# A change to a kernel

A Trainium2 kernel in raw Bass. Each change is traced through the code before it is run; then its result is given, and at the end why.

## The inputs

From the reference program:

~~~python
kernel_name = 'mk_hybrid_d1_jaxref_r8_a5a37f'
~~~

The reference program's inputs, by name, type and shape:

~~~text
L0_attn_a_x: float32 [4, 1024, 128]
L0_attn_a_cos: float32 [256, 128]
L0_attn_a_sin: float32 [256, 128]
L0_attn_a_Wq: float32 [128, 1024]
L0_attn_a_Wk: float32 [128, 3072]
L0_attn_a_Wv: float32 [128, 3072]
L0_attn_a_Wb: float32 [128, 24]
L0_attn_a_Wa: float32 [128, 8]
L0_attn_a_A_log: float32 [8]
L0_attn_a_dt_bias: float32 [8]
L0_attn_a_conv_q: float32 [1024, 4]
L0_attn_a_conv_k: float32 [3072, 4]
L0_attn_a_conv_v: float32 [3072, 4]
L0_attn_a_Wg: float32 [128, 1024]
L0_attn_a_rms_weight: float32 [128]
L0_attn_a_Wo: float32 [1024, 128]
L0_attn_b_ln_g: float32 [128]
L0_attn_b_ln_b: float32 [128]
L0_attn_b_Wx: float32 [128, 128]
L0_attn_b_Ww: float32 [128, 128]
L0_attn_b_bw: float32 [128]
L0_attn_b_Wk: float32 [128, 128]
L0_attn_b_Wv: float32 [128, 128]
L0_attn_b_Wr: float32 [128, 128]
L0_attn_b_Wo: float32 [128, 128]
L0_ffn_router_W: float32 [128, 15]
L0_ffn_router_b: float32 [15]
L0_ffn_sW1: float32 [128, 128]
L0_ffn_sb1: float32 [128]
L0_ffn_sW2: float32 [128, 128]
L0_ffn_sb2: float32 [128]
L0_ffn_eW1: float32 [15, 128, 128]
L0_ffn_eb1: float32 [15, 128]
L0_ffn_eW2: float32 [15, 128, 128]
L0_ffn_eb2: float32 [15, 128]
~~~

## The kernel

This version passes the check below. Parts that the changes do not touch are left out, as marked.

~~~python
import math
from contextlib import ExitStack
import numpy as np
import concourse.bass as bass
from concourse import mybir
F32 = mybir.dt.float32
BF16 = mybir.dt.bfloat16
ALU = mybir.AluOpType
ACT = mybir.ActivationFunctionType
AX = mybir.AxisListType
B, T, D = 4, 1024, 128
NTOK = B * T
NH, NHH, TAPS = 8, 3, 4
# ... lines 14 to 21 left out
TILE = 512
NT = NTOK // TILE
E_N, TOPK = 15, 3
# ... lines 25 to 58 left out
def need(eng, sem, n):
    if n >= 0:
        eng.wait_ge(sem, n + 1)
def prologue(nc, g, fetch):
    NC = T // TC
    QB = NTOK // 128 // B
    with ExitStack() as ctx:
        new_sem = semaphores(nc, ctx)
        sb = lambda n, s: ctx.enter_context(nc.sbuf_tensor("p_" + n, s, F32))
# ... lines 68 to 77 left out
        DEEP = 4
        gm = sb("gm", [128, DEEP, NC, TC])
        ex = g.ex
        pair = [ctx.enter_context(nc.psum_tensor(f"p_pair{i}", [128, 2, TILE], F32)) for i in range(2)]
# ... lines 82 to 89 left out
        raw_mm, x_ev, hat_mm, xn_ev, ga_mm = (sem(n) for n in ("raw_mm", "x_ready", "hat_mm", "xn_ready", "ga_mm"))
# ... lines 91 to 100 left out
        def _(sp):
            src = d["x"].rearrange("b t d -> (b t) d").rearrange("(j p) d -> p j d", p=128)
            sp.dma_start(g.ident[:, :], d["c_ident"]).then_inc(ld_id, 16)
# ... lines 104 to 134 left out
        def _(pe):
            def turn(dst, src, q, sem):
                for a in range(2):
                    for k in range(4):
                        last = nc.tensor.transpose(dst[:, a, 128 * k:128 * k + 128], src[:, QB * q + 4 * a + k, :], g.ident[:, :])
# ... lines 140 to 144 left out
            def hat(q):
                pe.wait_ge(hat_ev, q + 1)
                need(pe, xn_ev, 2 * q - 1)
                turn(HAT, xh, q, hat_mm)
            def gates(q):
                pe.wait_ge(xn_ev, 2 * q + 2)
# ... lines 151 to 161 left out
            gates(0)
            hat(2)
            gates(1)
            gates(2)
            hat(3)
            gates(3)
# ... lines 168 to 172 left out
            for h in range(NH):
                pe.wait_ge(gm_ev, h + 1)
                need(pe, ex_ev, h - 2)
                for a in range(2):
                    last = nc.tensor.matmul(GE[h % 2][:, a, :], after_bd[:, :], gm[:, h % DEEP, 16 * a:16 * (a + 1), :], start=True, stop=True)
                last.then_inc(ge_mm, 1)
        @block.scalar
        def _(act):
            def keep_x(q):
                for a in range(2):
                    act.wait_ge(raw_mm, 2 * q + a + 1)
                    nc.scalar.activation(g.xT[:, q, TILE * a:TILE * (a + 1)], RAW[:, a, :], ACT.Copy).then_inc(x_ev, 1)
            def square(q):
                act.wait_ge(cent_ev, q + 1)
                for j in range(QB * q, QB * (q + 1)):
                    last = nc.scalar.activation(sq[:, j, :], xh[:, j, :], ACT.Square, accum_out=var[:, j:j + 1])
                last.then_inc(sq_ev, 1)
            def keep_xn(q):
                for a in range(2):
                    act.wait_ge(hat_mm, 2 * q + a + 1)
                    nc.scalar.activation(g.xn[:, q, PAD + TILE * a:PAD + TILE * (a + 1)], HAT[:, a, :], ACT.Copy).then_inc(xn_ev, 1)
            for q in range(B):
                square(q)
                keep_x(q)
                if q >= 2:
                    keep_xn(q - 2)
            keep_xn(B - 2)
            keep_xn(B - 1)
            act.wait_ge(min_ev, 1)
            nc.scalar.activation(e[:, :, :], e[:, :, :], ACT.Exp).then_inc(e_ev, 1)
            act.wait_ge(w_in, 16 * 7)
            nc.scalar.activation(small[:, 2, :], small[:, 1, :], ACT.Exp).then_inc(al_ev, 1)
# ... lines 205 to 211 left out
            nc.scalar.activation(gx[:, :, :], GD[:, :, :], ACT.Exp).then_inc(gx_ev, 1)
            for h in range(NH):
                act.wait_ge(ge_mm, h + 1)
                nc.scalar.activation(ex[:, h, :], GE[h % 2][:, :, :].rearrange("p a x -> p (a x)"), ACT.Exp).then_inc(ex_ev, 1)
# ... lines 216 to 232 left out
        def _(dve):
# ... lines 234 to 265 left out
            bias = small[:, 0, :].unsqueeze(2).broadcast_to([128, NH, NC])
            nc.vector.tensor_tensor(z[:, :, :], GA[:, :, NHH * NH:32].rearrange("p c h -> p h c"), bias, ALU.add).then_inc(z_ev, 1)
# ... lines 268 to 291 left out
            def sums(h):
                if h == NH:
                    return
                need(dve, ge_mm, h - DEEP)
                nc.vector.tensor_tensor(gm[:, h % DEEP, :, :], gt[:, h, :].unsqueeze(2).broadcast_to([128, NC, TC]), upto, ALU.mult).then_inc(gm_ev, 1)
            dve.wait_ge(gt_ev, 1)
            for h in range(DEEP - 1):
                sums(h)
            for h in range(NH):
# ... lines 301 to 303 left out
                if h + DEEP - 1 < NH:
                    sums(h + DEEP - 1)
def delta_attention(nc, g):
# ... lines 307 to 313 left out
    with ExitStack() as ctx:
        new_sem = semaphores(nc, ctx)
        sb = lambda n, s, dt=F32: ctx.enter_context(nc.sbuf_tensor(n, s, dt))
# ... lines 317 to 354 left out
        S, Sg = two("S", [128, B, 128]), sb("Sg", [128, B, 128])
# ... lines 356 to 361 left out
        PP, TG = [pb(f"PP{i}", [128, TILE]) for i in range(2)], pb("TG", [128, U, 128])
        ZW, RA, RB, SD = pb("ZW", [128, U, 64]), pb("RA", [128, B, 128]), pb("RB", [128, B, 128]), pb("SD", [128, TILE])
# ... lines 364 to 901 left out
        def _(pe):
# ... lines 903 to 994 left out
            def ktr(N, hf):
# ... lines 996 to 1004 left out
                for u in units_of(hf):
                    last = nc.tensor.transpose(TG[:, u, :], kq[N % 2][:, u, :], g.ident[:, :])
# ... lines 1007 to 1011 left out
                    need(pe, ap_ev[hf], N - 1)
                else:
                    need(pe, kr_ev[hf], N)
                    need(pe, ksum_ev[hf], N)
                for u in units_of(hf):
                    last = mm(gram_bank(N, hf)[0:R, u % HU, :], kq[N % 2][:, u, 0:R], kq[N % 2][:, u, :], start=True, stop=True)
                last.then_inc(gram_mm[hf], 1)
            def vtr(N, hf):
                if not live(N):
                    return
                need(pe, vsilu_ev, N)
                need(pe, ap_ev[hf], last_of(N + BACK - 1))
                need(pe, vr_ev[hf], N - 1)
                for u in units_of(hf):
                    last = nc.tensor.transpose(TG[0:R, u, :], vt[:, u, :], g.ident[:, :])
                last.then_inc(vtr_mm[hf], 1)
            def zm(N):
                if not live(N):
                    return
                pe.wait_ge(ld_da[N % 2], 3 * uses(N))
                need(pe, yev_ev, N - 1)
                for u in range(U):
                    last = mm(ZW[0:64, u, :], apkB[N % 2][:, u, :], Dd[N % 2][:, u, :], start=True, stop=True)
                last.then_inc(zm_mm, 1)
            def wm(N):
                if not live(N):
                    return
                need(pe, zev_ev, N)
                pe.wait_ge(ld_y[N % 2], 3 * uses(N))
                for u in range(U):
                    last = mm(ZW[0:64, u, :], Zt[:, u, :], Yf[N % 2][:, u, BLK:R], start=True, stop=True)
                last.then_inc(wm_mm, 1)
            def m3(N):
                if not live(N):
                    return
                need(pe, w12_ev, N)
                for u in range(U):
                    last = mm(ZW[0:32, u, 32:64], Zt[:, u, 0:32], Yf[N % 2][:, u, 64:96], start=True, stop=True)
                last.then_inc(m3_mm, 1)
            def ot(N):
                if not live(N):
                    return
                need(pe, osb_ev, N)
                for cc in range(NCC):
                    last = nc.tensor.transpose(ot_ps[:, cc * 128:(cc + 1) * 128], osb[:, cc, :], g.ident[:, :])
                last.then_inc(ot_mm, 1)
            def out(N):
                if not live(N):
                    return
                need(pe, og_ev, N)
                mm(SD[:, 0:256], wo[N // KSTEPS % 2][:, :], og[:, :], start=True, stop=True).then_inc(out_mm, 1)
            for f in range(NF):
                r, c = f - BACK - 1, f - BACK
                v_tile(c, 0)
                v_tile(c, 1)
                ktr(f - 1, 1)
                ks(r, 0)
                ktr(f - 1, 0)
                zm(c)
                ot(r - 1)
                w_(r, 0)
                v_tile(c, 2)
                out(r - 1)
                gate_tile(c)
                sr(r, 0)
                k_tile(f, 1)
                o_(r, 0)
                k_tile(f, 0)
                wm(c)
                ks(r, 1)
                gram(f - 1, 0)
                k_tile(f, 2)
                w_(r, 1)
                gram(f - 1, 1)
                k_tile(f, 3)
                o_(r, 1)
                m3(c)
                vtr(c, 1)
                vtr(c, 0)
                sr(r, 1)
# ... lines 1092 to 1097 stand in the diff
        sb = lambda n, s: ctx.enter_context(nc.sbuf_tensor(tag + n, s, F32))
        pb = lambda n: ctx.enter_context(nc.psum_tensor(tag + n, [128, TILE], F32))
        sem = lambda n: new_sem(tag + n)
        per_e = lambda n: [sem(f"{n}{e}") for e in range(NE)]
        w1, w2 = sb("w1", [128, NE, 128]), sb("w2", [128, NE, 128])
        b1, b2 = sb("b1", [128, NE]), sb("b2", [NE, 128])
        rw, rb = sb("rw", [128, E_N]), sb("rb", [128, E_N])
        rows = sb("rows", [128, 2, 4, 128])
        sq = sb("sq", [128, 4, 128])
        nm, var, rs = (sb(n, [128, 2, 4]) for n in ("nm", "var", "rs"))
        mhalf = sb("mhalf", [128, 4])
        xo = sb("xo", [128, 2, 4, 128])
        lg = sb("lg", [128, 4, NE])
        mx, den = sb("mx", [128, 4]), sb("den", [128, 4])
        p20, m20 = sb("p20", [128, 4, 20]), sb("m20", [128, 4, 20])
        top = sb("top", [128, 4, 8])
        held = sb("held", [128, 2])
# ... lines 1115 to 1121 stand in the diff
        py = [pb(f"py{i}") for i in range(2)]
        pl, pt, pr = pb("pl"), pb("pt"), pb("pr")
        turn_bank = lambda n: (py[1] if n == 1 else pr)[:, :].rearrange("p (a d) -> p a d", a=4)
        rows_mm, sum_ev, mean_ev, cent_ev, sq_ev, ve_ev, rs_ev, hat_ev, hat_mm, xn_ev, mhalf_ev = (
            sem(n) for n in ("rows_mm", "row_sum", "row_mean", "centred", "squared", "var_eps", "root", "normed", "hat_mm", "xn_ready", "mhalf"))
        st_mm, st_ev, stored = sem("store_mm"), sem("store_rows"), [sem(f"stored{i}") for i in range(2)]
        h_mm, relu, hs_ev, y_mm = (per_e(n) for n in ("h_mm", "relu", "scaled_h", "y_mm"))
        lg_mm, bias_ev, mx_ev, sub_ev, exp_ev, den_ev, rden_ev, p_ev, top_ev, topf_ev, m_ev, cw_ev, ct_mm, ct_ev, acc_ev = (
            sem(n) for n in ("logit_mm", "biased", "max_ready", "sub_ready", "exp_ready", "den_ready", "rden_ready", "p_ready",
                             "top_ready", "top3_ready", "match_ready", "cw_ready", "ct_mm", "cwt_ready", "acc_ready"))
        zeroed, router_in, w1_in, w2_in, gates_out = (sem(n) for n in ("zeroed", "router_in", "w1_in", "w2_in", "gates_out"))
        gates_in = [[sem(f"gates_in{p}_{k}") for k in range(len(GROUPS))] for p in range(2)]
        block = ctx.enter_context(nc.Block())
        d = g.dram
        x_of = lambda i: g.xT[:, i // 2, TILE * (i % 2):TILE * (i % 2 + 1)]
        xn_of = lambda i: g.xn[:, i // 2, PAD + TILE * (i % 2):PAD + TILE * (i % 2 + 1)]
        @block.sync
        def _(sp):
            sp.dma_start(rw[:, :], d["router_W"], allow_slow_non_contiguous=True).then_inc(router_in, 16)
            sp.dma_start(rb[:, :], d["router_b"].partition_broadcast(128)).then_inc(router_in, 16)
            sp.dma_start(w1[:, 0:E_N, :], d["eW1"].rearrange("e d h -> d e h")).then_inc(w1_in, 16)
            sp.dma_start(w1[:, E_N, :], d["sW1"]).then_inc(w1_in, 16)
            sp.dma_start(b1[:, 0:E_N], d["eb1"].rearrange("e h -> h e"), allow_slow_non_contiguous=True).then_inc(w1_in, 16)
            sp.dma_start(b1[:, E_N:NE], d["sb1"].unsqueeze(1), allow_slow_non_contiguous=True).then_inc(w1_in, 16)
            sp.dma_start(w2[:, 0:E_N, :], d["eW2"].rearrange("e d h -> d e h")).then_inc(w2_in, 16)
            sp.dma_start(w2[:, E_N, :], d["sW2"]).then_inc(w2_in, 16)
            sp.dma_start(b2[0:E_N, :], d["eb2"]).then_inc(w2_in, 16)
            sp.dma_start(b2[E_N:NE, :], d["sb2"].unsqueeze(0)).then_inc(w2_in, 16)
            for n in range(NT):
                sp.wait_ge(ct_ev, n + 1)
                sp.dma_start(gates_d[n % 2], cwt[n % 2][0:E_N, :]).then_inc(gates_out, 16)
                sp.wait_ge(gates_out, 16 * (n + 1))
                need(sp, hs_ev[E_N - 1], n - 2)
                for k, (a, b) in enumerate(GROUPS):
                    sp.dma_start(gates[n % 2][:, a:b, :], gates_d[n % 2, a:b].partition_broadcast(128)).then_inc(gates_in[n % 2][k], 16)
        @block.tensor
        def _(pe):
            mm = nc.tensor.matmul
            def rows_of(n):
                if n >= NT:
# ... lines 1162 to 1167 stand in the diff
            def hat(n):
                if n >= NT:
                    return
                pe.wait_ge(hat_ev, n + 1)
                for a in range(4):
                    end = nc.tensor.transpose(turn_bank(n)[:, a, :], rows[:, n % 2, a, :], g.ident[:, :])
                end.then_inc(hat_mm, 1)
            def r_lg(n):
                if n == 0:
                    pe.wait_ge(router_in, 32)
                pe.wait_ge(xn_ev, n + 1)
                need(pe, bias_ev, n - 1)
                for a in range(4):
                    end = mm(pt[:, a * NE:a * NE + E_N], xn_of(n)[:, a * 128:(a + 1) * 128], rw[:, :], start=True, stop=True)
                end.then_inc(lg_mm, 1)
            def store_turn(n):
                pe.wait_ge(acc_ev, n + 1)
                pe.wait_ge(xn_ev, min(n + 3, NT))
                need(pe, st_ev, n - 1)
                for a in range(4):
                    end = nc.tensor.transpose(turn_bank(0)[:, a, :], x_of(n)[:, a * 128:(a + 1) * 128], g.ident[:, :])
                end.then_inc(st_mm, 1)
            def r_ct(n):
                pe.wait_ge(cw_ev, n + 1)
                need(pe, ct_ev, n - 1)
                for a in range(4):
                    end = nc.tensor.transpose(pl[0:NE, a * 128:(a + 1) * 128], cw[:, a, :], g.ident[:, :])
# ... lines 1195 to 1201 stand in the diff
                if e >= WIDE:
                    pe.wait_ge(relu[e - WIDE], n + 1)
                else:
                    need(pe, relu[NE + e - WIDE], n - 1)
                mm(ph[(n * NE + e) % WIDE][:, :], w1[:, e, :], xn_of(n), start=True, stop=True).then_inc(h_mm[e], 1)
            rows_of(0)
            rows_of(1)
            hat(0)
# ... lines 1210 to 1225 stand in the diff
                        rows_of(n + 2)
                    if e == 11:
                        hat(n + 2)
                    if n + 1 < NT:
                        if e == 0:
                            r_lg(n + 1)
                        if e == 7:
                            r_ct(n + 1)
                    if last and n and e == 14:
                        store_turn(n - 1)
            if last:
                store_turn(NT - 1)
        @block.scalar
        def _(act):
            def square(n):
                if n >= NT:
                    return
                act.wait_ge(cent_ev, n + 1)
                need(act, sq_ev, n - 1)
                for a in range(4):
                    end = nc.scalar.activation(sq[:, a, :], rows[:, n % 2, a, :], ACT.Square, accum_out=var[:, n % 2, a:a + 1])
                end.then_inc(sq_ev, 1)
            def keep_xn(n):
                if n >= NT:
                    return
                act.wait_ge(hat_mm, n + 1)
                nc.scalar.activation(xn_of(n).rearrange("p (a d) -> p a d", a=4), turn_bank(n), ACT.Copy).then_inc(xn_ev, 1)
            def keep_out(n):
                act.wait_ge(st_mm, n + 1)
                if n >= 2:
                    act.wait_ge(stored[n % 2], 16 * (n // 2))
                nc.scalar.activation(xo[:, n % 2, :, :], turn_bank(0), ACT.Copy).then_inc(st_ev, 1)
                act.wait_ge(st_ev, n + 1)
                dst = d["out"].rearrange("b t d -> (b t) d")[TILE * n:TILE * (n + 1), :].rearrange("(a p) d -> p a d", p=128)
                nc.scalar.dma_start(dst, xo[:, n % 2, :, :]).then_inc(stored[n % 2], 16)
# ... lines 1261 to 1266 stand in the diff
            keep_xn(1)
            r_exp(0)
            act.wait_ge(w1_in, 64)
# ... lines 1270 to 1290 stand in the diff
        @block.gpsimd
        def _(pool):
            nc.gpsimd.memset(mhalf[:, :], -0.5).then_inc(mhalf_ev, 1)
            pool.wait_ge(mhalf_ev, 1)
            for n in range(NT):
                pool.wait_ge(ve_ev, n + 1)
                need(pool, hat_ev, n - 2)
                nc.gpsimd.tensor_tensor(rs[:, n % 2, :], var[:, n % 2, :], mhalf[:, :], ALU.pow).then_inc(rs_ev, 1)
        @block.vector
        def _(dve):
            spread = lambda t, n: t[:, n % 2, :].unsqueeze(2).broadcast_to([128, 4, 128])
            def centre(n):
                if n >= NT:
                    return
                dve.wait_ge(rows_mm, n + 1)
                need(dve, mean_ev, n - 2)
                nc.vector.tensor_reduce(nm[:, n % 2, :], turn_bank(n), AX.X, ALU.add).then_inc(sum_ev, 1)
                dve.wait_ge(sum_ev, n + 1)
                nc.vector.tensor_scalar(nm[:, n % 2, :], nm[:, n % 2, :], -1.0 / D, None, ALU.mult).then_inc(mean_ev, 1)
                dve.wait_ge(mean_ev, n + 1)
                need(dve, hat_mm, n - 2)
                nc.vector.tensor_tensor(rows[:, n % 2, :, :], turn_bank(n), spread(nm, n), ALU.add).then_inc(cent_ev, 1)
            def var_eps(n):
                if n >= NT:
                    return
                dve.wait_ge(sq_ev, n + 1)
                nc.vector.tensor_scalar(var[:, n % 2, :], var[:, n % 2, :], 1.0 / D, 1e-5, ALU.mult, ALU.add).then_inc(ve_ev, 1)
            def norm(n):
                if n >= NT:
                    return
                dve.wait_ge(rs_ev, n + 1)
                nc.vector.tensor_tensor(rows[:, n % 2, :, :], rows[:, n % 2, :, :], spread(rs, n), ALU.mult).then_inc(hat_ev, 1)
            def r_sub(n):
                dve.wait_ge(lg_mm, n + 1)
                if n == 0:
                    dve.wait_ge(router_in, 32)
                need(dve, p_ev, n - 1)
                v = lg[:, :, 0:E_N]
                nc.vector.tensor_tensor(v, pt[:, 0:4 * NE].rearrange("p (a e) -> p a e", e=NE)[:, :, 0:E_N], rb[:, :].unsqueeze(1).broadcast_to([128, 4, E_N]), ALU.add).then_inc(bias_ev, 1)
                dve.wait_ge(bias_ev, n + 1)
                nc.vector.tensor_reduce(mx[:, :], v, AX.X, ALU.max).then_inc(mx_ev, 1)
                dve.wait_ge(mx_ev, n + 1)
                nc.vector.tensor_tensor(v, v, mx[:, :].unsqueeze(2).broadcast_to([128, 4, E_N]), ALU.subtract).then_inc(sub_ev, 1)
            def r_top(n):
                dve.wait_ge(exp_ev, n + 1)
                nc.vector.tensor_reduce(den[:, :], lg[:, :, 0:E_N], AX.X, ALU.add).then_inc(den_ev, 1)
                dve.wait_ge(den_ev, n + 1)
                nc.vector.reciprocal(den[:, :], den[:, :]).then_inc(rden_ev, 1)
                dve.wait_ge(rden_ev, n + 1)
                nc.vector.tensor_tensor(p20[:, :, 0:E_N], lg[:, :, 0:E_N], den[:, :].unsqueeze(2).broadcast_to([128, 4, E_N]), ALU.mult).then_inc(p_ev, 1)
                dve.wait_ge(p_ev, n + 1)
                nc.vector.memset(held[:, 0:1], 0.0)
                for a in range(4):
                    end = nc.vector.max(top[:, a, :], p20[:, a, :])
                end.then_inc(top_ev, 1)
                dve.wait_ge(top_ev, n + 1)
                nc.vector.memset(top[:, :, TOPK:8], -1.0).then_inc(topf_ev, 1)
                dve.wait_ge(topf_ev, n + 1)
                nc.vector.memset(held[:, 1:2], 0.0)
                for a in range(4):
                    end = nc.vector.match_replace(m20[:, a, :], top[:, a, :], p20[:, a, :], -2.0)
                end.then_inc(m_ev, 1)
                dve.wait_ge(m_ev, n + 1)
                need(dve, ct_mm, n - 1)
                nc.vector.scalar_tensor_tensor(cw[:, :, 0:E_N], m20[:, :, 0:E_N], -1.5, p20[:, :, 0:E_N], ALU.is_lt, ALU.mult).then_inc(cw_ev, 1)
            def r_cwt(n):
                dve.wait_ge(ct_mm, n + 1)
                need(dve, y_mm[0], n - 2)
                if n >= 2:
                    dve.wait_ge(gates_out, 16 * (n - 1))
                nc.vector.tensor_copy(cwt[n % 2][:, :], pl[0:NE, :]).then_inc(ct_ev, 1)
            nc.vector.memset(p20[:, :, :], -1.0)
            nc.vector.memset(cw[:, :, :], 1.0).then_inc(zeroed, 1)
            dve.wait_ge(zeroed, 1)
            centre(0)
            centre(1)
            var_eps(0)
            norm(0)
            var_eps(1)
            norm(1)
            r_sub(0)
            r_top(0)
            def add(n):
                dve.wait_ge(y_mm[NE - 1], n + 1)
                nc.vector.tensor_tensor(x_of(n), py[n % 2][:, :], x_of(n), ALU.add).then_inc(acc_ev, 1)
            r_cwt(0)
            for n in range(NT):
                for e in range(NE):
                    if n and e == 2:
                        add(n - 1)
                    dve.wait_ge(relu[e], n + 1)
                    if e >= DEEP:
                        dve.wait_ge(y_mm[e - DEEP], n + 1)
                    else:
                        need(dve, y_mm[NE + e - DEEP], n - 1)
# ... lines 1386 to 1394 stand in the diff
                        var_eps(n + 2)
                    if e == 10:
                        norm(n + 2)
                    if n + 1 < NT:
                        if e == 2:
                            r_sub(n + 1)
                        if e == 5:
                            r_top(n + 1)
                        if e == 8:
                            r_cwt(n + 1)
            add(NT - 1)
def decay_attention(nc, g):
    NG = NTOK // 128
    NGB = NG // B
    LV = 7
    MASKED, W = 7, 64
    with ExitStack() as ctx:
        new_sem = semaphores(nc, ctx)
        sb = lambda n, s: ctx.enter_context(nc.sbuf_tensor("b_" + n, s, F32))
        sem = lambda n: new_sem("b_" + n)
        w = sb("w", [128, 6, 128])
        bw, neg_bw = sb("bw", [128, 1]), sb("neg_bw", [128, 1])
        gain = sb("gain", [128, 2])
        masks = sb("masks", [128, MASKED, W])
        bmask = sb("bmask", [128, 128])
        F, rF, kB = (sb(n, [128, NTOK]) for n in ("F", "rF", "kB"))
        V = sb("V", [128, NG, 128])
        Pc = sb("Pc", [128, NG, 2, W])
        loaded, gain_in = sem("loaded"), sem("gain_in")
        d = g.dram
        loads = [(w[:, i, :], d["b_" + n]) for i, n in enumerate(("Wx", "Ww", "Wk", "Wv", "Wr", "Wo"))] + [
            (bw[:, :], d["b_bw"].unsqueeze(1)), (masks[:, :, :].rearrange("p a b -> p (a b)"), d["c_bmasks"]), (bmask[:, :], d["c_bdiag"])]
        def fetch(sp):
            sp.dma_start(gain[:, 0:1], d["b_ln_g"].unsqueeze(1)).then_inc(gain_in, 16)
            sp.dma_start(gain[:, 1:2], d["b_ln_b"].unsqueeze(1)).then_inc(gain_in, 16)
            for dst, src in loads:
                sp.dma_start(dst, src).then_inc(loaded, 16)
        rows, sq = sb("rows", [128, 2, 4, 128]), sb("sq", [128, 4, 128])
        nm, var, rs = (sb(n, [128, 2, 4]) for n in ("nm", "var", "rs"))
        mhalf = sb("mhalf", [128, 4])
        P = sb("P", [128, NG, 2, 128])
        kBr = sb("kBr", [128, NG, 128])
        z1 = sb("z1", [128, 2, TILE])
        S = sb("S", [128, 2, B, 128])
        uS = sb("uS", [128, 2, B, 128])
        oT = sb("oT", [128, 2, B, 128])
        pair = [ctx.enter_context(nc.psum_tensor(f"b_pair{i}", [128, 2, TILE], F32)) for i in range(4)]
        bank = [pair[i // 2][:, i % 2, :] for i in range(8)]
        mm = nc.tensor.matmul
        zx, zx_ev, z_mm, f_ev, k_mm, k_ev, r_mm, r_ev, v_mm, v_ev, nb_ev = (
            sem(n) for n in ("zx", "zx_ready", "z_mm", "f_ready", "k_mm", "k_ready", "r_mm", "r_ready", "v_mm", "v_ready", "neg_bias"))
        p_mm, p_ev, far_ev, up_ev, t_ev, cleared, spread_ev = (
            sem(n) for n in ("p_mm", "p_ready", "far_ready", "up_ready", "rk_updated", "p_cleared", "p_spread"))
        kt_mm, kt_ev, u_mm, u_ev, s_ev, a_mm, o_ev, y_mm, y_ev, z_ev = (
            sem(n) for n in ("kt_mm", "kt_ready", "u_mm", "u_ready", "s_ready", "a_mm", "o_ready", "y_mm", "y_ready", "s_zero"))
        NEAR = MASKED * B
        FAR = [(l, b) for l in range(MASKED, LV + 1) for b in range(B)]
        NP = NEAR + len(FAR)
        pair_of = lambda n: 3 if n < 2 * B else n % 4
        before = {n: max((m for m in range(n) if pair_of(m) == pair_of(n)), default=None) for n in range(NP)}
        far_no = {key: NEAR + i for i, key in enumerate(FAR)}
        rows_mm, sum_ev, mean_ev, cent_ev, sq_ev, ve_ev, rs_ev, hat_ev, hat_mm, xn_ev, mhalf_ev = (
            sem(n) for n in ("rows_mm", "row_sum", "row_mean", "centred", "squared", "var_eps", "root", "normed", "hat_mm", "xn_ready", "mhalf"))
        turned, hatted = (bank[i].rearrange("p (a d) -> p a d", a=4) for i in (4, 5))
        x_of = lambda i: g.xT[:, i // 2, TILE * (i % 2):TILE * (i % 2 + 1)]
        xn_of = lambda i: g.xn[:, i // 2, PAD + TILE * (i % 2):PAD + TILE * (i % 2 + 1)]
        block = ctx.enter_context(nc.Block())
        @block.sync
        def _(sp):
            fetch(sp)
        def steps():
            for i in range(NT):
                yield "tile", i
                for l in range(2):
                    b, odd = divmod(i - 2 - l, 2)
                    if not odd and 0 <= b < B - 1:
                        yield "near", (l, b)
            yield "near", (0, B - 1)
            yield "near", (1, B - 1)
            for l in range(2, LV + 1):
# ... lines 1475 to 1483 left out
        def _(pe):
            def rows_of(i):
                if i >= NT:
                    return
                need(pe, cent_ev, i - 1)
                for a in range(4):
                    last = nc.tensor.transpose(turned[:, a, :], x_of(i)[:, a * 128:(a + 1) * 128], g.ident[:, :])
                last.then_inc(rows_mm, 1)
            def hat(i):
                if i >= NT:
                    return
                pe.wait_ge(hat_ev, i + 1)
                need(pe, xn_ev, i - 1)
                for a in range(4):
                    last = nc.tensor.transpose(hatted[:, a, :], rows[:, i % 2, a, :], g.ident[:, :])
                last.then_inc(hat_mm, 1)
            def tile(i):
                x = xn_of(i)
                rows_of(i + 2)
                pe.wait_ge(xn_ev, i + 1)
# ... lines 1504 to 1516 left out
            def pair_free(n):
                m = before[n]
                if m is None:
                    if pair_of(n) < 3:
                        for ev in (k_ev, r_ev, f_ev, v_ev, xn_ev, cent_ev):
                            pe.wait_ge(ev, NT)
# ... lines 1523 to 1569 left out
            for q in range(NG // 4):
                need(pe, kt_ev, q - 2)
                for a in range(4):
                    i = 4 * q + a
                    last = nc.tensor.transpose(bank[q % 2][:, a * 128:(a + 1) * 128], kB[:, i * 128:(i + 1) * 128], g.ident[:, :])
# ... lines 1575 to 1606 left out
        def _(act):
            def square(i):
                if i >= NT:
                    return
                act.wait_ge(cent_ev, i + 1)
                need(act, sq_ev, i - 1)
                for a in range(4):
                    last = nc.scalar.activation(sq[:, a, :], rows[:, i % 2, a, :], ACT.Square, accum_out=var[:, i % 2, a:a + 1])
                last.then_inc(sq_ev, 1)
            def keep_xn(i):
                if i >= NT:
                    return
                act.wait_ge(hat_mm, i + 1)
                nc.scalar.activation(xn_of(i), bank[5], ACT.Identity, scale=gain[:, 0:1], bias=gain[:, 1:2]).then_inc(xn_ev, 1)
            def tile(i):
# ... lines 1622 to 1625 left out
                nc.scalar.activation(rF[:, TILE * i:TILE * (i + 1)], bank[2], ACT.Sigmoid).then_inc(r_ev, 1)
                keep_xn(i + 1)
                act.wait_ge(z_mm, i + 1)
                nc.scalar.activation(F[:, TILE * i:TILE * (i + 1)], bank[0], ACT.Sigmoid, scale=-1.0, bias=neg_bw[:, :]).then_inc(f_ev, 1)
                square(i + 2)
# ... lines 1631 to 1645 left out
            square(0)
            square(1)
            act.wait_ge(gain_in, 32)
            keep_xn(0)
            act.wait_ge(nb_ev, 1)
            for i in range(NT):
                tile(i)
            act.wait_ge(cleared, NT)
# ... lines 1654 to 1665 left out
        def _(pool):
            nc.gpsimd.memset(mhalf[:, :], -0.5).then_inc(mhalf_ev, 1)
            pool.wait_ge(mhalf_ev, 1)
            for i in range(NT):
# ... lines 1670 to 1674 left out
        def _(dve):
            EPS = 1e-5
            spread = lambda t, i: t[:, i % 2, :].unsqueeze(2).broadcast_to([128, 4, 128])
            def centre(i):
                if i >= NT:
# ... lines 1680 to 1687 left out
            def var_eps(i):
                if i >= NT:
# ... lines 1690 to 1692 left out
            def norm(i):
                if i >= NT:
# ... lines 1695 to 1697 left out
            def tile(i):
# ... lines 1699 to 1702 left out
                nc.vector.tensor_copy(kB[:, TILE * i:TILE * (i + 1)], bank[1]).then_inc(k_ev, 1)
# ... lines 1704 to 1716 left out
            def merge(l, b):
# ... lines 1718 to 1723 left out
                hs = 1 << (l - 1)
                v = lambda t: t[:, s0:s1].rearrange("p (n two h) -> p n two h", two=2, h=hs)
                fv, rv, kv = v(F), v(rF), v(kB)
                sh = [128, T // (2 * hs), hs]
                mid, end = fv[:, :, 0, hs - 1:hs].broadcast_to(sh), fv[:, :, 1, hs - 1:hs].broadcast_to(sh)
# ... lines 1729 to 1773 left out
def build(nc, dram, phases="abcd"):
    with ExitStack() as ctx:
        sb = lambda n, s, dt=F32: ctx.enter_context(nc.sbuf_tensor(n, s, dt))
# ... lines 1777 to 1780 left out
        g.ident = sb("ident", [128, 128])
# ... lines 1782 to 1810 left out
~~~

## The check

Each version is built for the chip and then run in the instruction-level simulator with its race detector on. The run must end, and the outputs must be finite and agree with the reference within bounds. A version can fail by a data race, a semaphore race, a deadlock, NaN or inf, wrong values, a read of memory that it has not written, or a refusal by the build. The simulator fills memory that was never written with NaN and refuses most reads of bytes that still belong to an earlier tile.

## Change 1, to the kernel above

~~~diff
--- before.py
+++ after.py
@@ -1092,6 +1092,7 @@
 def normed_mixture(nc, g, tag, last=False):
     NE = E_N + 1
     DEEP = 4
+    LEAD = E_N + 1
     GROUPS = [(0, 4), (4, 8), (8, 12), (12, E_N)]
     with ExitStack() as ctx:
         new_sem = semaphores(nc, ctx)
@@ -1115,7 +1116,8 @@
         cw = sb("cw", [128, 4, NE])
         cwt = [sb(f"cwt{i}", [NE, TILE]) for i in range(2)]
         gates = [sb(f"gates{i}", [128, E_N, TILE]) for i in range(2)]
-        hr, hs = sb("hr", [128, DEEP, TILE]), sb("hs", [128, DEEP, TILE])
+        hr, hs = sb("hr", [128, NE, TILE]), sb("hs", [128, DEEP, TILE])
+        warm = sb("warm", [128, 1])
         gates_d = nc.dram_tensor(tag + "gates_d", (2, E_N, TILE), F32, kind="Internal").ap()
         WIDE = 3
         ph = [pb(f"ph{i}") for i in range(WIDE)]
@@ -1162,6 +1164,8 @@
                     return
                 if n > 1:
                     pe.wait_ge(xn_ev, n)
+                if last:
+                    need(pe, st_ev, n - 4)
                 for a in range(4):
                     end = nc.tensor.transpose(turn_bank(n)[:, a, :], x_of(n)[:, a * 128:(a + 1) * 128], g.ident[:, :])
                 end.then_inc(rows_mm, 1)
@@ -1195,7 +1199,7 @@
                 end.then_inc(ct_mm, 1)
             def hidden(n, e):
                 n, e = n + e // NE, e % NE
-                if n == NT:
+                if n >= NT:
                     return
                 if e == 0:
                     pe.wait_ge(xn_ev, n + 1)
@@ -1210,16 +1214,18 @@
             r_lg(0)
             hat(1)
             pe.wait_ge(w1_in, 64)
-            hidden(0, 0)
-            hidden(0, 1)
+            for e in range(WIDE):
+                hidden(0, e)
             r_ct(0)
+            for e in range(WIDE, LEAD):
+                hidden(0, e)
             pe.wait_ge(w2_in, 64)
             for n in range(NT):
                 pe.wait_ge(ct_ev, n + 1)
                 need(pe, acc_ev, n - 2)
                 mm(py[n % 2][:, :], b2[:, :], cwt[n % 2][:, :], start=True, stop=False)
                 for e in range(NE):
-                    hidden(n, e + 2)
+                    hidden(n, e + LEAD)
                     pe.wait_ge(hs_ev[e], n + 1)
                     mm(py[n % 2][:, :], w2[:, e, :], hs[:, e % DEEP, :], start=False, stop=e == NE - 1).then_inc(y_mm[e], 1)
                     if e == 1:
@@ -1261,6 +1267,7 @@
             def r_exp(n):
                 act.wait_ge(sub_ev, n + 1)
                 nc.scalar.activation(lg[:, :, 0:E_N], lg[:, :, 0:E_N], ACT.Exp).then_inc(exp_ev, 1)
+            nc.scalar.activation(warm[:, :], g.ident[:, 0:1], ACT.Exp)
             square(0)
             square(1)
             keep_xn(0)
@@ -1270,21 +1277,19 @@
             for n in range(NT):
                 for e in range(NE):
                     act.wait_ge(h_mm[e], n + 1)
-                    if e >= DEEP:
-                        act.wait_ge(hs_ev[e - DEEP], n + 1)
-                    else:
-                        need(act, hs_ev[NE + e - DEEP], n - 1)
-                    nc.scalar.activation(hr[:, e % DEEP, :], ph[(n * NE + e) % WIDE][:, :], ACT.Relu, bias=b1[:, e:e + 1]).then_inc(relu[e], 1)
-                    if n + 1 < NT:
-                        if e == 3:
-                            r_exp(n + 1)
-                    if e == 6:
-                        square(n + 2)
-                    if e == 13:
-                        keep_xn(n + 2)
-                    if last and n and e == 15:
-                        keep_out(n - 1)
+                    need(act, hs_ev[e], n - 1)
+                    nc.scalar.activation(hr[:, e, :], ph[(n * NE + e) % WIDE][:, :], ACT.Relu, bias=b1[:, e:e + 1]).then_inc(relu[e], 1)
+                    if n:
+                        if e == 2:
+                            r_exp(n)
+                        if e == 5:
+                            square(n + 1)
+                        if e == 13:
+                            keep_xn(n + 1)
+                    if last and n > 1 and e == 15:
+                        keep_out(n - 2)
             if last:
+                keep_out(NT - 2)
                 keep_out(NT - 1)
                 for i in range(2):
                     act.wait_ge(stored[i], 16 * (NT // 2))
@@ -1386,9 +1391,9 @@
                     if e < E_N:
                         if e % 4 == 0:
                             dve.wait_ge(gates_in[n % 2][e // 4], 16 * (n // 2 + 1))
-                        nc.vector.tensor_tensor(hs[:, e % DEEP, :], gates[n % 2][:, e, :], hr[:, e % DEEP, :], ALU.mult).then_inc(hs_ev[e], 1)
+                        nc.vector.tensor_tensor(hs[:, e % DEEP, :], gates[n % 2][:, e, :], hr[:, e, :], ALU.mult).then_inc(hs_ev[e], 1)
                     else:
-                        nc.vector.tensor_copy(hs[:, e % DEEP, :], hr[:, e % DEEP, :]).then_inc(hs_ev[e], 1)
+                        nc.vector.tensor_copy(hs[:, e % DEEP, :], hr[:, e, :]).then_inc(hs_ev[e], 1)
                     if e == 4:
                         centre(n + 2)
                     if e == 7:
~~~

### Trace

1. Hunks in order.
 - `LEAD = E_N + 1` = 16.
 - `hr` grows from 4 to 16 slots, and `warm` [128, 1] is new.
 - `rows_of` gains `need(pe, st_ev, n - 4)` when `last`.
 - `hidden` returns on `n >= NT`.
 - The PE prologue issues all 16 hidden matmuls of tile 0, split around `r_ct(0)`. The loop calls `hidden(n, e + LEAD)`, touching banks `ph`, `h_mm` and `relu`.
 - ACT gains a warm Exp.
 - The ACT loop waits `hs_ev[e]` for the previous tile and renumbers `r_exp(n)`, `square(n + 1)`, `keep_xn(n + 1)` and `keep_out(n - 2)`.
 - DVE reads `hr[:, e, :]`.

2. Names and operands. `warm` is written by ACT and read by nobody. Its source `g.ident[:, 0:1]` is loaded with `ld_id` in the prologue block, and the transposes there already use it. The operands are SBUF to SBUF, legal for ScalarE. `hr` adds 12 × 2 KiB = 24 KiB per partition. The other allocations of `g` are left out, so no total can be formed.

3. PE prologue. Could it block? `hidden(0, 0..2)` use `need(pe, relu[13..15], -1)`, which is no wait. `r_ct(0)` waits `cw_ev` ≥ 1, which comes from `r_top(0)` after `r_exp(0)`, issued by ACT before its loop. `hidden(0, 3)` waits `relu[0]` ≥ 1, which ACT gives after `h_mm[0]` ≥ 1. Through e = 15 each waits on the relu three back, and ACT's tile 0 has no `hs_ev` wait. The prologue runs through.

4. Main loop lead. At PE trip (n, e), `hidden(n, e + 16)` becomes `hidden(n + 1, e)`. At n = 0, e = 0 it needs `xn_ev` ≥ 2, and `keep_xn(1)` stands in the ACT prologue. At n = 3, e = 0 it needs `xn_ev` ≥ 5, which is `keep_xn(4)` in ACT trip n = 3, e = 13. That needs `hat(4)`, from PE trip n = 2, e = 11. At n = 7, n becomes 8 and the call returns. The `ph` bank (16n + e) % 3 was last used three matmuls earlier, and the relu wait covers that user: for e = 0 it is `relu[13]` ≥ n + 1, inside tile n when tile n + 1 is written. Closed.

5. `hr` reuse. ACT writes `hr[:, e, :]` for tile n after `need(act, hs_ev[e], n - 1)`, meaning `hs_ev[e]` ≥ n, so DVE has finished reading tile n - 1. DVE reads after `relu[e]` ≥ n + 1. Both directions are ordered.

6. Does the shifted ACT work deadlock against DVE? ACT trip n now runs beside PE and DVE trip n - 1. DVE trip n does `r_sub(n + 1)` at e = 2. ACT `r_exp(n + 1)` follows `relu(n + 1, 2)`, which needs `hs(n, 2)` and `hidden(n + 1, 2)`, both already issued. DVE `r_top(n + 1)` at e = 5 can then pass. `centre(n + 2)` at e = 4 feeds `square(n + 2)` after `relu(n + 1, 5)`, which needs `hs(n, 5)`. `var_eps(n + 2)` stands at e = 7, later. `norm(n + 2)` at e = 10 precedes `hat(n + 2)` at e = 11. No cycle here.

7. `keep_out`. ACT trip n, e = 15 runs `keep_out(n - 2)` and waits `st_mm` ≥ n - 1, from `store_turn(n - 2)` in PE trip n - 1, e = 14. Tiles 0 to 5 come from n = 2 to 7, and 6 and 7 follow the loop. All eight are stored. The added wait in `rows_of(n + 2)` is `st_ev` ≥ n - 1, so the stored rows of n - 2, the last ones put in the bank, have left it before new rows land. That side of the bank is guarded, with no deadlock.

8. The other side of the same bank. `turn_bank(k)` is `pr` for every k except 1. In the `last` call, PE trip n writes `pr` by `hat(n + 2)` at e = 11, then by `store_turn(n - 1)` at e = 14. Between them `keep_xn(n + 2)` must read `pr`. Which wait holds the second write back?
 - `store_turn(n - 1)` waits `acc_ev` ≥ n, `xn_ev` ≥ min(n + 2, 8) and `st_ev` ≥ n - 1. `keep_xn(n + 2)` raises `xn_ev` to n + 3, so the `xn_ev` wait covers only `keep_xn(n + 1)`.
 - Before the change, `keep_xn(n + 2)` stood on ACT at trip n, e = 13, ahead of `relu(n, 14)`. PE's `hs_ev[14]` ≥ n + 1 at e = 14 carried that order, since ACT's queue is strict FIFO as the Trainium skill's PSUM page says.

9. With the change, `keep_xn(n + 2)` stands in ACT trip n + 1, e = 13. Take n = 1: `hat(3)` writes `pr` at PE e = 11. At e = 14 PE has waited:
 - `relu[11]` ≥ 3, inside `hidden(2, 14)`;
 - `hs_ev[14]` ≥ 2, which rests on `relu(1, 14)`;
 - in `store_turn(0)`, `acc_ev` ≥ 1 and `xn_ev` ≥ 3; `need(pe, st_ev, -1)` is none.

 The furthest ACT point any of these implies is `relu(2, 11)`. `keep_xn(3)` follows `relu(2, 13)`. DVE's waits up to `hs(1, 14)` reach no further: `exp_ev` at e = 5 rests on e = 2 and `sq_ev` at e = 7 on e = 5 of ACT trip 2. Nothing orders the read of `pr` before the write of `pr`.

10. Is the overlap near in time? `relu(2, 13)` must wait for `hs(1, 13)`, then `keep_xn(3)` follows it. PE's store turn needs only `hs(1, 14)`, one DVE multiply later. The two accesses are about due together. The same PE-write against ScalarE-read on one bank is what the Trainium skill's PSUM page calls a collision. If the turn comes first, `xn` of tile 3 receives rows of x, and values go wrong. The pattern repeats for n = 1 to 5; for n = 6 and 7 `hat` returns and `xn_ev` ≥ 8 covers all.

11. Remaining places. `square(n + 1)` writes `var` slots after `cent_ev`, guarded as before. `gates` slots wait `hs_ev[14]` for n - 2, unchanged. `py` waits `acc_ev` for n - 2.

12. Weighing. The hidden lead, `hr`, the router chain and the final stores hold. The unordered pair is PE's `store_turn(n - 1)` against ACT's `keep_xn(n + 2)` on bank `pr`, in the last mixture, first at n = 1. A race detector should meet it before any comparison; wrong values rank second. Forecast: a data race on PSUM.

Verdict before the run: it fails with a data race (chance of passing: 6 in 100).

### Result

The version failed with a data race.

~~~text
PsumBankConflict: PSUM bank conflict (core 0): Activation READ(f2pr) and the earlier PE WRITE(f2pr) both use PSUM bank 7, partitions 0-31, and nothing orders them: the earlier instruction is PE instruction #14666 and engine Activation is only synchronized with PE instructions through #14659.
Prior Instruction I-62171 :  PE Matmult out=[dt.float32@f2pr_set+384:[[512, 128], [1, 128]]] in=[dt.float32@ident_set:[[128, 128], [1, 128]], dt.float32@xT_set+384:[[4096, 128], [1, 128]]] start_tensor_calc=True stop_tensor_calc=True is_transpose=True tile_size=(128, 128) tile_position=(0, 0)  update:S[f2store_mm]++1
Current Instruction I-62866 : ACT Activation wait:S[f2hat_mm]>=4 out=[dt.float32@xn_set+1542:[[4108, 128], [1, 512]]] in=[dt.float32@f2pr_set:[[512, 128], [1, 512]], 0, 1, 0] func=ActivationFunctionType.Copy  update:S[f2xn_ready]++1
~~~

## Trying a fix

Steps 8 to 10 found this. I-62171 is the fourth transpose of `store_turn(0)`; I-62866, waiting `f2hat_mm` ≥ 4, is `keep_xn(3)`. PE #14666 lies past #14659. The moved `keep_xn(n + 1)` is the trigger; `store_turn` must wait for that evacuation itself, which keeps ACT's new order.

~~~diff
--- before.py
+++ after.py
@@ -1187,5 +1187,5 @@
             def store_turn(n):
                 pe.wait_ge(acc_ev, n + 1)
-                pe.wait_ge(xn_ev, min(n + 3, NT))
+                pe.wait_ge(xn_ev, min(n + 4, NT))
                 need(pe, st_ev, n - 1)
                 for a in range(4):
~~~

`store_turn(n - 1)` now waits `xn_ev` ≥ min(n + 3, 8), so `keep_xn(n + 2)` has read `pr`. The risk is deadlock: that read follows `relu(n + 1, 13)`, which needs `hidden(n + 1, 13)`, `hs(n, 13)` and `hat(n + 2)`, all issued or reachable before PE's e = 14. `keep_out(n - 2)` precedes it on ACT and needs only the previous trip's turn. No space or count changes; a fault hidden in left-out lines is the remaining doubt. Chance of passing: 91 in 100.

The patched version passed the check.

The run confirms that the pair is ordered and that the longer wait closes no cycle; the patched version was not run on a chip. The patch cures the fault and keeps the whole change. It gives up PE's freedom to turn stored rows before ACT's copy. "needs only the previous trip's turn" is false: `keep_out` also waits `stored[n % 2]` from its third tile on. "No space or count changes" misses the awaited `xn_ev` count, up by one until `NT` caps it.

## Why change 1 failed

The rule, from the code, is that the next write of `pr` must be ordered after the read, by a wait on the reader or through another wait that implies it. In the passing kernel `keep_xn(n + 2)` stood before `relu[14]` of the same ACT trip, so PE's `hs_ev[14]` wait held the turn back. The `xn_ev` wait never covered that copy itself.

A chip could meet the fault. A write that lands before the copy gives `xn` raw x rows. The Trainium skill's PSUM page says simultaneous PE write and ScalarE read of one bank and quadrant raise `PSUM_COLLISION`. Neither was run.

The trace in hindsight. The forecast was right, by the true cause. Steps 8 and 9 decided it and hold: the counts of `xn_ev` and the furthest relu that PE had waited for both stop short of the copy. The message also shows the PE write met first, as step 10 held possible.

Step 2 closed the read of `g.ident` on prologue lines partly left out, and left the SBUF total open; the build got as far as a simulated run, so space was not the obstacle. The patched version keeps `warm`, the 16-slot `hr` and the place of `keep_xn(n + 1)` at e = 13. Step 10's wrong values were not run.

To carry over. When a change moves the read of a reused buffer later in its engine's order, find the writes of that buffer (in PSUM, of that bank) by other engines that must follow, and recount whether their waits, direct or through other engines, still reach that read; an order once carried by a neighbouring instruction's semaphore can be lost with the move.
